# A change to a kernel

A Trainium2 kernel in raw Bass. Each change is traced through the code before it is run; then its result is given, and at the end why.

## The kernel

This version passes the check below. Parts that the changes do not touch are left out, as marked.

~~~python
from contextlib import ExitStack
import numpy as np
import concourse.bass as bass
from concourse import mybir
F32 = mybir.dt.float32
BF16 = mybir.dt.bfloat16
U16 = mybir.dt.uint16
I32 = mybir.dt.int32
ALU = mybir.AluOpType
ACT = mybir.ActivationFunctionType
AX = mybir.AxisListType
P = 128
# ... lines 13 to 23 left out
    def __init__(self, sem, per, credit=0):
        self.sem, self.per, self.credit = sem, per, credit
# ... lines 26 to 30 left out
def need(eng, signal, step, k):
    if isinstance(step, int) and signal.count(step, k) <= 0:
        return
    eng.wait_ge(signal.sem, signal.count(step, k))
# ... lines 35 to 38 left out
def shift(step, n):
    return Step(step.var, step.mul, step.add + n) if isinstance(step, Step) else step + n
# ... lines 41 to 56 left out
class FFNSignals:
    def __init__(self, sig, name, E):
        self.row = sig(name + "_row", 1)
# ... lines 60 to 67 left out
        self.y_add = sig(name + "_y_add", 1, credit=1)
        self.b2_add = sig(name + "_b2_add", E)
class MLPSignals:
    def __init__(self, sig, picks, slow):
        self.turned = sig("mlp_turned", 1)
        self.kept = sig("mlp_kept", 1)
        self.row = sig("mlp_row", 1)
# ... lines 75 to 80 left out
        self.pick = sig("mlp_pick", picks)
        self.check = sig("mlp_check", 1)
# ... lines 83 to 87 left out
        self.y_add = sig("mlp_y_add", 1, credit=1)
# ... lines 89 to 111 left out
def build(nc, x_in, w_attn, b_attn, w_proj, b_proj, w_gate, w_up, w_down,
          gate_w, gate_b, w1_in, b1_in, w2_in, b2_in, k_alibi, q_alibi, out, stop=None):
    B, S, D = x_in.shape
    H = k_alibi.shape[1]
    HD = D // H
    KC = D // P
    T = B * S // P
    TB = S // P
    E = w1_in.shape[0]
    I = w_gate.shape[0]
# ... lines 122 to 124 left out
    HT = D // P
# ... lines 126 to 135 left out
    with ExitStack() as ctx:
        def sem(name):
            return ctx.enter_context(nc.semaphore(name))
        def sig(name, per, credit=0):
            return Signal(sem(name), per, credit)
# ... lines 141 to 162 left out
        NBIAS = 3 * D + D + E * D
        bias3 = sb("bias3", [P, NBIAS], BF16)
        B_ATTN, B_PROJ, B_1 = 0, 3 * D, 4 * D
# ... lines 166 to 179 left out
        ones32 = sb("ones32", [P, P], F32)
# ... lines 181 to 196 left out
        failed = sb("failed", [P, 1], F32)
# ... lines 198 to 202 left out
        wqkv = sb("wqkv", [P, KC, 3 * D], F32)
        qk_tok = sb("qk_tok", [P, TB, 2 * D], F32)
        parts = sb("parts", [P, 2, 3, HT, S], BF16)
        resid = sb("resid", [P, 2, 2 * S], F32)
        gathered_end = at[0]
        wproj = sb("wproj", [P, KC, D], F32)
        actT = sb("actT", [P, KC, S], F32)
# ... lines 210 to 226 left out
        b_raw = sb("b_raw", [P, NBIAS], F32)
# ... lines 228 to 230 left out
        w1_sb = sb("w1_sb", [P, E, KC, D], F32)
        w2_sb = sb("w2_sb", [P, E, KC, D], F32)
# ... lines 233 to 235 left out
        hT = sb("hT", [P, 2, KC, P], F32, h_sb_at)
        funs = sb("funs", [P, 2, 3, D], F32)
        act_tok = sb("act_tok", [P, 2, 2, D], F32)
        aT = sb("aT", [P, 2, KC, P], F32)
# ... lines 240 to 243 left out
        wgT = sb("wgT", [P, KC, I], F32, region[0])
        wuT = sb("wuT", [P, KC, I], F32, region[1])
# ... lines 246 to 248 left out
        down_raw = sb("down_raw", [P, KC, I], F32, arena)
        assert 4 * KC * I <= 4 * E * KC * D
# ... lines 251 to 253 left out
        mlp_prod = sb("mlp_prod", [P, I], F32)
        mlp_flag = sb("mlp_flag", [P, I], BF16)
        at_prodT = max(at[0], 0)
        prodT = sb("prodT", [P, IC, P], F32, at_prodT)
# ... lines 258 to 264 stand in the diff
        stat = sig("stat", 2 * TB)
        rstd_ok = sig("rstd_ok", 2)
        h_ok = sig("h_ok", TB)
        hT_ps = sig("hT_ps", TB)
# ... lines 269 to 271 left out
        k_out = sig("k_out", TB)
        tr_ps = sig("tr_ps", 4)
        part1 = sig("part1", 4)
# ... lines 275 to 281 stand in the diff
        s_ps = sig("s_ps", NG)
        max_ok = sig("max_ok", 2 * NG)
        nm_cut = sig("nm_cut", 4)
# ... lines 285 to 298 left out
        norm2, norm3, norm4 = NormSignals(sig, "norm2"), NormSignals(sig, "norm3"), NormSignals(sig, "norm4")
        route1, route2 = RouteSignals(sig, "route1", E), RouteSignals(sig, "route2", E)
        ffn1, ffn2 = FFNSignals(sig, "ffn1", E), FFNSignals(sig, "ffn2", E)
# ... lines 302 to 309 stand in the diff
        out_v = out.rearrange("b (j p) d -> p (b j) d", p=P)
        gate_v = gate_row[:, :].rearrange("p (d e) -> p d e", e=E)
        bias1 = bias3[:, B_1:B_1 + E * D].rearrange("p (e n) -> p e n", e=E)
# ... lines 313 to 315 left out
        check_ps = ps[0:1, 7, 0:1]
        up_ps = ps[:, 3:6, :].rearrange("p b n -> p (b n)")[:, 0:I]
        ROW_BANK, CHECK_BANK, PROD_BANK, Y_BANK = 6, 7, (6, 7, 6), 7
        block = ctx.enter_context(nc.Block())
# ... lines 320 to 328 stand in the diff
            sp.dma_start(gate_row[:, :], gate_w.rearrange("d e -> (d e)").partition_broadcast(P)).then_inc(gate_in, 16)
            sp.dma_start(gate_bias[:, :], gate_b.partition_broadcast(P)).then_inc(gate_in, 16)
            sp.dma_start(b2_row[:, :, :].rearrange("p e n -> p (e n)"),
# ... lines 332 to 344 stand in the diff
                            sp.dma_start(
                                stack[HD * t:HD * t + HD, hs, :],
                                cuts[side, term[1 - side]].rearrange("(h d) t -> d h t", d=HD)[:, hs, :],
                            ).then_inc(scat[half].sem, 16)
            gather(0, -1)
            with sp.Fori(0, B - 1) as b:
                gather(b + 1, b)
            need(sp, qkv_ps, B - 1, 3 * TB)
# ... lines 353 to 361 stand in the diff
                sp.dma_start(raw[:, 0:I // P, :], w[0:full].rearrange("(c p) n -> p c n", p=P)).then_inc(mlp_w_in, 16)
                if full < I:
                    sp.dma_start(raw[0:I - full, I // P, :], w[full:I]).then_inc(mlp_w_in, 16)
            if stop == 0:
# ... lines 366 to 372 stand in the diff
                need(sp, ffn1.b2_add, T - 1, E)
                sp.dma_start(out_v, x_sb[:, :, :]).then_inc(out_done, 16)
                sp.wait_ge(out_done, 16)
                sp.wait_ge(mlp_w_in, 64)
                return
            need(sp, ffn1.pre, T - 1, 2)
# ... lines 379 to 390 stand in the diff
                sp.dma_start(out_v[:, n, :], x_sb[:, n, :]).then_inc(out_done, 16)
            sp.wait_ge(out_done, 16 * T)
        @block.gpsimd
        def _(pool):
# ... lines 395 to 400 left out
            def constants():
# ... lines 402 to 404 left out
                nc.gpsimd.memset(ones32[:, :], 1.0).then_inc(consts, 1)
# ... lines 406 to 419 left out
                nc.gpsimd.tensor_tensor(text[:, :], ones32[:, :], vision[:, :], ALU.subtract).then_inc(consts, 1)
# ... lines 421 to 424 left out
            def ln(b):
                need_apart(pool, stat, b, 2 * TB)
                nc.gpsimd.tensor_scalar(spread[:, :], moments[:, :, 1], EPS, None, ALU.add).then_inc(rstd_ok.sem, 1)
                need(pool, rstd_ok, b, 1)
# ... lines 429 to 435 stand in the diff
                                            parts[:, side, 1, 2 * pair:2 * pair + 2, :], ALU.subtract
                                            ).then_inc(part3.sem, 1)
            def values(b):
# ... lines 439 to 467 left out
            def take_row(ffn, n, i, before):
                need(pool, before.rows, n, 1)
                need_apart(pool, ffn.hT_ps, shift(n, -2), 1)
                nc.gpsimd.tensor_copy(h_cur[:, i, :], h_all[:, index(n), :]).then_inc(ffn.row.sem, 1)
# ... lines 472 to 482 left out
            ffn_pool(ffn1, norm2, norm3)
# ... lines 484 to 495 left out
            ffn_pool(ffn2, norm4, None)
        @block.scalar
        def _(act):
            act.sem_inc(route1.mag.sem, 1)
            act.sem_inc(route2.mag.sem, 1)
# ... lines 501 to 509 stand in the diff
                for j in range(TB):
                    need(act, hT_ps, b, j + 1)
                    nc.scalar.copy(actT[:, :, j * P:(j + 1) * P],
                                   work[j].rearrange("p (c t) -> p c t", c=KC)).then_inc(hT_ok.sem, 1)
                for j in range(TB):
                    need(act, qkv_ps, b, 3 * j + 1)
                    nc.scalar.mul(qk_tok[:, j, 0:D], work[j % 2], SCALE).then_inc(qv_out.sem, 1)
                    need(act, qkv_ps, b, 3 * j + 3)
                    nc.scalar.copy(v_stage[:, j, :], work[j % 2]).then_inc(qv_out.sem, 1)
            def maxima(b):
                need(act, nmT_ps, b, 1)
                nc.scalar.copy(nmaxT[0:MAX_PARTS * H, :],
                               work[0].bitcast(BF16)[0:MAX_PARTS * H, 0:S]).then_inc(nmT_ok.sem, 1)
                need(act, nmT_ok, b, 1)
                for m in range(MAX_PARTS):
                    act.dma_start(qst[SROWS + m:SROWS + m + 1, :, :],
# ... lines 526 to 532 stand in the diff
                    if f >= 1:
                        second_part(b, f - 1)
# ... lines 535 to 541 stand in the diff
            def attend(b):
                for g in range(NG):
                    need(act, sT_ps, b, g + 1)
                    if g >= 2:
# ... lines 546 to 548 left out
                for j in range(TB):
                    need(act, oT_ps, b, j + 1)
                    nc.scalar.copy(actT[:, :, j * P:(j + 1) * P],
                                   work[j].rearrange("p (c t) -> p c t", c=KC)).then_inc(oT_ok.sem, 1)
            def magnitudes(norm, route, step):
                need(act, norm.rows, step, 1)
                t = index(step)
                need(act, route.mag, shift(step, -1), 1)
                nc.scalar.activation(abs_junk[:, :], h_all[:, t, :], ACT.Abs,
                                     accum_out=abs_sum[:, bass.ds(t, 1)]).then_inc(route.mag.sem, 1)
            project(0)
            cut(0, range(4))
            with act.Fori(0, B - 1) as b:
                project(b + 1)
# ... lines 563 to 567 left out
            for t in range(T - 2 * TB):
                magnitudes(norm2, route1, t)
            attend(B - 1)
            for t in range(T - 2 * TB, T):
                magnitudes(norm2, route1, t)
            if stop == 0:
                return
            def route_act(route):
                need(act, route.shifted, 0, 1)
                nc.scalar.activation(tiny[:, 10, :], tiny[:, 0, :], ACT.Exp).then_inc(route.exp.sem, 1)
            def functions(ffn, n, i, s):
                need(act, ffn.pre, n, s + 1)
                need(act, ffn.mix, shift(n, -1), 4 * (s + 1))
# ... lines 581 to 584 left out
            def ffn_act_step(ffn, n, i, back, front, mid):
                if back:
                    for s in range(2):
                        need(act, ffn.aT_ps, shift(n, -2), s + 1)
                        nc.scalar.copy(aT[:, s, :, :], ps[:, 4 + s, :].rearrange("p (c t) -> p c t", c=KC)
                                       ).then_inc(ffn.aT.sem, 1)
                if front:
                    need(act, ffn.hT_ps, n, 1)
                    nc.scalar.copy(hT[:, i, :, :], ps[:, 7, :].rearrange("p (c t) -> p c t", c=KC)
                                   ).then_inc(ffn.hT.sem, 1)
                if mid:
                    functions(ffn, shift(n, -1), 1 - i, 1)
                if front:
# ... lines 598 to 606 left out
            route_act(route1)
            ffn_act(ffn1)
# ... lines 609 to 612 left out
            for u in range(3 * IC):
                need(act, mlp.turned, u, 1)
                c, n = u % IC, rows_of(u)
                if u < 2 * IC:
                    nc.scalar.copy((wgT, wuT)[u // IC][:, :, c * P:c * P + n],
                                   ps[:, u % 6, :].rearrange("p (c t) -> p c t", c=KC)[:, :, 0:n]
# ... lines 619 to 621 left out
            def gate_act(n, i):
                need(act, mlp.hT_ps, n, 1)
                nc.scalar.copy(hT[:, i, :, :], ps[:, ROW_BANK, :].rearrange("p (c t) -> p c t", c=KC)
                               ).then_inc(mlp.hT.sem, 1)
            def sizes(n):
                need(act, mlp.gate, n, 1)
                need(act, mlp.prod, shift(n, -1), 3)
                need(act, mlp.slow, shift(n, -1), SLOW)
# ... lines 630 to 633 left out
            def mlp_act_step(n, i, back, front):
                if front:
                    gate_act(shift(n, 1), 1 - i)
                if front:
                    sizes(shift(n, 1))
                if back:
                    magnitudes(norm4, route2, shift(n, -1))
# ... lines 641 to 647 left out
            magnitudes(norm4, route2, T - 1)
            if stop == 2:
                return
            route_act(route2)
            ffn_act(ffn2)
        @block.vector
        def _(dve):
            def ln(b, first):
# ... lines 656 to 663 left out
                    nc.vector.tensor_scalar(h_sb[:, j, :], x_sb[:, b * TB + j, :], moments[:, j, 0:1],
                                            rstd[:, j:j + 1], ALU.subtract, ALU.mult).then_inc(h_ok.sem, 1)
            def keys(b, j):
                need(dve, qkv_ps, b, 3 * j + 2)
# ... lines 668 to 674 stand in the diff
                    r = resid[:, f % 2, :].rearrange("p (h t) -> p h t", h=2)
                    nc.vector.tensor_tensor(r, work[f % 2].rearrange("p (h t) -> p h t", h=2),
                                            parts[:, side, 0, 2 * pair:2 * pair + 2, :],
                                            ALU.subtract).then_inc(res1.sem, 1)
# ... lines 679 to 699 left out
            def second_norm(b, j, part):
# ... lines 701 to 705 left out
                else:
                    logit_rows(norm2, route1, t)
# ... lines 708 to 743 left out
            def logit_rows(norm, route, step):
                need(dve, norm.rows, step, 1)
                t = index(step)
                for e in range(E):
                    need(dve, route.logit, step, e)
                    nc.vector.scalar_tensor_tensor(out=junk[:, :], in0=h_all[:, t, :], scalar=1.0,
                                                   in1=gate_v[:, 0:D, e], op0=ALU.mult, op1=ALU.mult,
                                                   accum_out=logits[:, t, e:e + 1]).then_inc(route.logit.sem, 1)
            def cut_bias(lo, hi, n):
                r = t = b_raw[0:65, lo:hi]
                nc.vector.tensor_copy(b_p1[0:65, lo:hi], r).then_inc(bias_cut, 1)
                dve.wait_ge(bias_cut, n + 1)
                nc.vector.tensor_tensor(t, r, b_p1[0:65, lo:hi], ALU.subtract).then_inc(bias_cut, 1)
                dve.wait_ge(bias_cut, n + 2)
                nc.vector.tensor_copy(b_p2[0:65, lo:hi], t).then_inc(bias_cut, 1)
                nc.vector.tensor_copy(bias3[0:1, lo:hi], b_p1[0:1, lo:hi]).then_inc(bias_cut, 1)
                dve.wait_ge(bias_cut, n + 3)
                nc.vector.tensor_copy(bias3[32:33, lo:hi], b_p2[32:33, lo:hi]).then_inc(bias_cut, 1)
                nc.vector.tensor_tensor(bias3[64:65, lo:hi], t[64:65], b_p2[64:65, lo:hi],
                                        ALU.subtract).then_inc(bias_cut, 1)
            nc.vector.memset(b_raw[0:65, :], 0.0).then_inc(bias_zero, 1)
            nc.vector.memset(bias3[0:65, :], 0.0).then_inc(bias_zero, 1)
            dve.sem_inc(x_add.sem, TB)
            dve.sem_inc(route1.logit.sem, 1)
            dve.sem_inc(route2.logit.sem, 1)
            dve.wait_ge(x_first, 16)
            ln(0, True)
            dve.wait_ge(bias_in, 48)
            dve.wait_ge(bias_zero, 2)
            cut_bias(B_ATTN, B_ATTN + 3 * D, 0)
# ... lines 774 to 779 left out
            dve.wait_ge(gate_in, 48)
# ... lines 781 to 796 left out
            def route_dve(route):
                done = [0]
                def link(ins):
                    done[0] += 1
                    ins.then_inc(route.chain.sem, 1)
                    dve.wait_ge(route.chain.sem, done[0])
                def row(i, n):
                    return tiny[:, i, 0:n]
                tt, ts = nc.vector.tensor_tensor, nc.vector.tensor_scalar
                need(dve, route.logit, T - 1, E)
                need(dve, route.sums, 0, 1)
                ratio, vis = row(3, B), row(4, B)
                link(ts(vis, ps[:, 6, 0:B], 1.0 / (VISION * D), 1e-8, ALU.mult, ALU.add))
                link(nc.vector.reciprocal(row(5, B), vis))
                link(nc.vector.scalar_tensor_tensor(out=ratio, in0=ps[:, 6, B:2 * B], scalar=1.0 / ((S - VISION) * D),
                                                    in1=row(5, B), op0=ALU.mult, op1=ALU.mult))
                rg = row(6, B * E).rearrange("p (b e) -> p b e", b=B)
# ... lines 814 to 816 left out
                lg = row(7, T * E).rearrange("p (t e) -> p t e", t=T)
                link(tt(lg.rearrange("p (b j) e -> p b j e", b=B), logits[:, :, :].rearrange("p (b j) e -> p b j e", b=B),
                        rg.unsqueeze(2).broadcast_to([P, B, TB, E]), ALU.add))
                link(nc.vector.tensor_reduce(row(8, T), lg, AX.X, ALU.max))
                tt(row(0, T * E).rearrange("p (t e) -> p t e", t=T), lg,
                   row(8, T).unsqueeze(2).broadcast_to([P, T, E]), ALU.subtract).then_inc(route.shifted.sem, 1)
                need(dve, route.exp, 0, 1)
                ex = row(10, T * E).rearrange("p (t e) -> p t e", t=T)
                link(nc.vector.tensor_reduce(row(8, T), ex, AX.X, ALU.add))
                link(nc.vector.reciprocal(row(11, T), row(8, T)))
                p = row(12, T * E).rearrange("p (t e) -> p t e", t=T)
                link(tt(p, ex, row(11, T).unsqueeze(2).broadcast_to([P, T, E]), ALU.mult))
                pf = p.rearrange("p (b j) e -> p b j e", b=B)[:, :, 0, :]
                ab, ac, bc = row(14, B), row(15, B), row(16, B)
# ... lines 831 to 833 left out
                rank = row(17, E * B).rearrange("p (e b) -> p e b", e=E)
# ... lines 835 to 839 left out
                sel = row(19, 2 * E * B)
                for s_ in range(2):
                    link(ts(sel[:, s_ * E * B:(s_ + 1) * E * B], row(17, E * B), float(s_), None, ALU.is_equal))
# ... lines 843 to 845 left out
                nc.vector.tensor_copy(row(20, T * E).bitcast(BF16)[:, 0:2 * E * B], sel).then_inc(route.rank.sem, 1)
                a, b, c = p[:, :, 0], p[:, :, 1], p[:, :, 2]
                top = row(13, 2 * T).rearrange("p (s t) -> p s t", s=2)
                link(tt(row(14, T), a, b, ALU.max))
                link(tt(row(15, T), a, b, ALU.min))
                link(tt(top[:, 0, :], row(14, T), c, ALU.max))
                link(tt(row(16, T), row(14, T), c, ALU.min))
                link(tt(top[:, 1, :], row(15, T), row(16, T), ALU.max))
                link(tt(row(17, T), top[:, 0, :], top[:, 1, :], ALU.add))
                link(ts(row(17, T), row(17, T), 1e-8, None, ALU.add))
                link(nc.vector.reciprocal(row(18, T), row(17, T)))
                link(tt(top, top, row(18, T).unsqueeze(1).broadcast_to([P, 2, T]), ALU.mult))
                need(dve, route.spread, 0, 1)
# ... lines 859 to 865 left out
                ts(coef[:, :, :, 2], coef[:, :, :, 2], 0.5, None, ALU.mult).then_inc(route.coef.sem, 1)
                need(dve, route.coef, 0, 1)
# ... lines 868 to 883 left out
            def finish(ffn, n, after, route):
# ... lines 885 to 887 left out
                nc.vector.tensor_tensor(x, ps[:, 6, :], x, ALU.add).then_inc(ffn.y_add.sem, 1)
                need(dve, ffn.y_add, n, 1)
# ... lines 890 to 895 left out
            def ffn_dve_step(ffn, n, i, after, back, front, mid):
                if mid:
                    mix(ffn, shift(n, -1), 1 - i, 1)
                if back:
                    finish(ffn, shift(n, -2), after, None)
                if front:
                    mix(ffn, n, i, 0)
            def ffn_dve(ffn, after):
                dve.sem_inc(ffn.y_add.sem, 1)
# ... lines 905 to 911 left out
            route_dve(route1)
            ffn_dve(ffn1, norm3)
            if stop == 1:
                return
            def search(n):
                k = [0]
                def link(ins):
                    ins.then_inc(mlp.pick.sem, 1)
                    k[0] += 1
                    need(dve, mlp.pick, n, k[0])
# ... lines 922 to 933 left out
                need_apart(dve, mlp.prodT_ps, shift(n, -1), 3)
                link(nc.vector.scalar_tensor_tensor(out=mlp_prod[:, :], in0=mlp_size[:, :], scalar=guess[:, :],
                                                    in1=mlp_size[:, :], op0=ALU.is_lt, op1=ALU.mult))
                need_apart(dve, mlp.pick, n, k[0])
# ... lines 938 to 940 left out
                need_apart(dve, mlp.pick, n, k[0])
# ... lines 942 to 947 left out
                link(nc.vector.tensor_scalar(failed[:, :], cut_count[:, :], float(KEEP), None, ALU.not_equal))
                assert k[0] == PICKS, (k[0], PICKS)
            def product(n):
# ... lines 951 to 955 left out
                need_apart(dve, mlp.check, n, 1)
                nc.vector.tensor_copy(failures[0:1, :], check_ps).then_inc(mlp.prod.sem, 1)
# ... lines 958 to 963 left out
            def search_bits(n):
# ... lines 965 to 996 left out
                                                    in1=mlp_flag[:, :], op0=ALU.is_le, op1=ALU.mult))
                link(nc.vector.scalar_tensor_tensor(out=mlp_flag[:, :], in0=mlp_size[:, :], scalar=cut,
                                                    in1=mlp_flag[:, :], op0=ALU.is_ge, op1=ALU.subtract))
# ... lines 1000 to 1009 stand in the diff
            dve.sem_inc(mlp.y_add.sem, 1)
            dve.wait_ge(bits_set, BITS + 17)
# ... lines 1012 to 1019 stand in the diff
                    need(dve, mlp.prodT_ps, n, k + 1)
                    chunks = min(4, IC - 4 * k)
                    if k == 2 and I % P:
# ... lines 1023 to 1028 left out
                        nc.vector.tensor_copy(prodT[0:m, IC - 1, :], ps[0:m, PROD_BANK[2], chunks * P:(chunks + 1) * P]
                                       ).then_inc(mlp.prodT.sem, 1)
            mlp_dve_step(0, 0, False)
            with dve.Fori(0, T // 2 - 1) as b:
# ... lines 1033 to 1039 stand in the diff
            ffn_dve(ffn2, None)
        @block.tensor
        def _(pe):
            def biased(out_ap, at_col, first):
                return nc.tensor.matmul(out_ap, ones16[0:65, :], bias3[0:65, at_col:at_col + D], start=first, stop=False)
            def turn_rows(b):
                need(pe, h_ok, b, TB)
                for j in range(TB):
                    need(pe, x_add, b - 2, j + 1)
                    for c in range(KC):
# ... lines 1050 to 1056 stand in the diff
                elif j == 0 and n == 1:
                    need(pe, hT_ok, b, 2)
                elif (j, n) in ((0, 2), (1, 1), (1, 2)):
                    need(pe, qv_out, b, {(0, 2): 1, (1, 1): 2, (1, 2): 3}[(j, n)])
# ... lines 1061 to 1079 stand in the diff
                    elif f == 1:
                        need(pe, qv_out, b, 4)
                    elif f == 2:
                        need(pe, res1, b, 1)
# ... lines 1084 to 1086 left out
                    for i in range(2):
                        for j in range(TB):
                            m = nc.tensor.transpose(
                                work[f % 2][:, i * S + j * P:i * S + (j + 1) * P],
                                qk_tok[:, j, side * D + (2 * pair + i) * P:side * D + (2 * pair + i + 1) * P],
                                ident[:, :])
                    m.then_inc(tr_ps.sem, 1)
            def masked(bank, mask, cols):
                return nc.tensor.matmul(cols, ident16[:, :], mask, start=True, stop=False, skip_group_check=True)
            def diagonal(mask, n):
                return mask[:, :].unsqueeze(1).broadcast_to([P, n, P])
            def scores(b, between):
                for g in range(NG):
# ... lines 1100 to 1104 left out
                    nc.tensor.matmul(sl[:, 0, :].rearrange("p (h k) -> p h k", h=G), ident16[:, :], diagonal(maskS, G),
                                     start=True, stop=False, skip_group_check=True)
                    for s in range(2):
                        nc.tensor.matmul(sl[:, 1 + s, :].rearrange("p (h k) -> p h k", h=2)[:, :, P:S], ident16[:, :],
                                         diagonal(maskS, 2), start=True, stop=False, skip_group_check=True)
                    for i in range(G):
                        h = g * G + i
                        nc.tensor.matmul(sl[:, 0, i * P:(i + 1) * P], qst[0:SROWS, h, 0:P],
                                         kst[0:SROWS, h, 0:P], start=False, stop=True, skip_group_check=True)
                        m = nc.tensor.matmul(sl[:, 1 + i // 2, (i % 2) * S:(i % 2 + 1) * S],
                                             qst[0:SROWS, h, P:S], kst[0:SROWS, h, :],
                                             start=False, stop=True, skip_group_check=True)
# ... lines 1117 to 1125 left out
            def scores_t(b, g):
# ... lines 1127 to 1129 left out
                nc.tensor.matmul(sl[:, 0, :].rearrange("p (h k) -> p h k", h=G), ident16[:, :], diagonal(maskT, G),
                                 start=True, stop=False, skip_group_check=True)
                for s in range(2):
                    nc.tensor.matmul(sl[:, 1 + s, :].rearrange("p (h k) -> p h k", h=2)[:, :, 0:P], ident16[:, :],
                                     diagonal(maskT, 2), start=True, stop=False, skip_group_check=True)
                for i in range(G):
                    h = g * G + i
                    nc.tensor.matmul(sl[:, 0, i * P:(i + 1) * P], kst[0:MROWS, h, P:S],
                                     qst[0:MROWS, h, P:S], start=False, stop=True, skip_group_check=True)
                    m = nc.tensor.matmul(sl[:, 1 + i // 2, (i % 2) * S:(i % 2 + 1) * S],
                                         kst[0:MROWS, h, 0:P], qst[0:MROWS, h, :],
                                         start=False, stop=True, skip_group_check=True)
                m.then_inc(sT_ps.sem, 1)
            def weigh(b, g):
                need(pe, exp_ok, b, g + 1)
                w = work[g % 2]
                for i in range(G):
                    h = g * G + i
                    nc.tensor.matmul(w[32 * i:32 * i + 2 * HD, 0:S], v_ones[:, 0, h, :],
                                     probsT[:, g % 2, D + i * S:D + (i + 1) * S],
                                     start=True, stop=False, tile_position=(0, 32 * i), skip_group_check=True)
                for i in range(G):
                    h = g * G + i
                    m = nc.tensor.matmul(w[32 * i:32 * i + 2 * HD, P:S], v_ones[:, 1, h, :],
                                         probsT[:, g % 2, i * P:(i + 1) * P],
                                         start=False, stop=True, tile_position=(0, 32 * i), skip_group_check=True)
                m.then_inc(pv_ps.sem, 1)
            def back(b, g):
# ... lines 1158 to 1162 left out
            def attend(b, last):
                need(pe, nm_in, b, nm_in.per)
                need(pe, v_copy, b, 1)
                for g in range(NG + 2):
# ... lines 1167 to 1177 left out
                    if g >= 2:
                        back(b, g - 2)
                need(pe, norm_ok, b, NG)
                for j in range(TB):
                    for c in range(KC):
# ... lines 1183 to 1185 left out
                for j in range(TB):
                    need(pe, oT_ok, b, j + 1)
                    for c in range(KC):
                        nc.tensor.matmul(work[j], actT[:, c, j * P:(j + 1) * P], wproj[:, c, :],
                                         start=(c == 0), stop=False)
                    nc.tensor.matmul(work[j], ones16[0:65, :], bias3[0:65, B_PROJ:B_PROJ + D],
# ... lines 1192 to 1199 stand in the diff
            pe.wait_ge(wproj_in, 16)
            pe.wait_ge(bias_cut, 12)
            with pe.Fori(0, B - 1) as b:
                def between(g):
                    if g == 0:
                        turn_rows(b + 1)
                    elif g <= 3 * TB:
                        project_part(b + 1, (g - 1) // 3, (g - 1) % 3)
# ... lines 1208 to 1217 left out
            def route_pe(route):
                need(pe, route.mag, T - 1, 1)
                first, second = abs_sum[:, 0:T:2], abs_sum[:, 1:T:2]
                nc.tensor.matmul(ps[:, 6, 0:B], vision[:, :], first, start=True, stop=True, skip_group_check=True)
                nc.tensor.matmul(ps[:, 6, B:2 * B], text[:, :], first, start=True, stop=False, skip_group_check=True)
                nc.tensor.matmul(ps[:, 6, B:2 * B], ones32[:, :], second, start=False, stop=True,
                                 skip_group_check=True).then_inc(route.sums.sem, 1)
# ... lines 1225 to 1231 stand in the diff
                        need(pe, ffn.mix, m, 4 * s + 4)
                        for c in range(KC):
                            last = nc.tensor.transpose(ps[:, 4 + s, c * P:(c + 1) * P],
                                                       act_tok[:, i, s, c * P:(c + 1) * P], ident[:, :])
                        last.then_inc(ffn.aT_ps.sem, 1)
                if front:
                    need(pe, ffn.row, n, 1)
                    for c in range(KC):
                        last = nc.tensor.transpose(ps[:, 7, c * P:(c + 1) * P], h_cur[:, i, c * P:(c + 1) * P],
                                                   ident[:, :])
                    last.then_inc(ffn.hT_ps.sem, 1)
                if back:
                    for s in range(2):
                        e = pe.value_load(experts[0:1, s, expert_of(m)], min_val=0, max_val=E - 1)
                        if s == 0:
                            need(pe, ffn.y_add, shift(m, -1), 1)
                        need(pe, ffn.aT, m, s + 1)
                        for c in range(KC):
                            last = nc.tensor.matmul(ps[:, 6, :], aT[:, s, c, :], w2_sb[:, e, c, :],
# ... lines 1251 to 1256 stand in the diff
                            need(pe, ffn.hT, n, 1)
                        for c in range(KC):
                            nc.tensor.matmul(ps[:, 2 * i + s, :], hT[:, i, c, :], w1_sb[:, e, c, :],
                                             start=(c == 0), stop=False)
                        nc.tensor.matmul(ps[:, 2 * i + s, :], ones16[0:65, :],
                                         bias1[0:65, e, :], start=False, stop=True).then_inc(ffn.pre.sem, 1)
            def expert_of(n):
                if isinstance(n, Step):
# ... lines 1265 to 1281 stand in the diff
                pe.wait_ge(mlp_w_in, 64)
                for u in range(3 * IC):
                    which, c = divmod(u, IC)
                    n = min(P, I - c * P)
                    if which == 2 and c == 0:
                        pe.wait_ge(down_in, 16)
                    need(pe, mlp.kept, u - 6, 1)
                    for k in range(KC):
# ... lines 1290 to 1297 left out
            def wide(first_bank, n_hT, w, signal):
                for q in range(0, I, D):
                    m = min(D, I - q)
                    for c in range(KC):
                        last = nc.tensor.matmul(ps[:, first_bank + q // D, 0:m], hT[:, n_hT, c, :], w[:, c, q:q + m],
                                                start=(c == 0), stop=(c == KC - 1))
                last.then_inc(signal.sem, 1)
            def mlp_turn_row(n, i):
                need(pe, mlp.row, n, 1)
                for c in range(KC):
                    last = nc.tensor.transpose(ps[:, ROW_BANK, c * P:(c + 1) * P],
                                               h_cur[:, i, c * P:(c + 1) * P], ident[:, :])
                last.then_inc(mlp.hT_ps.sem, 1)
            def mlp_gate(n, i):
# ... lines 1312 to 1330 stand in the diff
                    if k == 0 and front:
                        need(pe, mlp.hT, shift(n, 1), 1)
                    elif k == 2:
                        need(pe, mlp.prodT, n, 1)
                    for c in range(4 * k, min(4 * k + 4, IC)):
                        m = min(P, I - c * P)
                        last = nc.tensor.transpose(ps[0:m, PROD_BANK[k], (c - 4 * k) * P:(c - 4 * k + 1) * P],
                                                   mlp_prod[:, c * P:c * P + m], ident[:, :])
                    last.then_inc(mlp.prodT_ps.sem, 1)
                for c in range(IC):
                    m = min(P, I - c * P)
                    if c == 0:
                        need(pe, mlp.prodT, n, 2)
                    elif c == 8:
                        need(pe, mlp.prodT, n, 3)
                    elif c == IC - 1:
                        need(pe, mlp.prodT, n, 4)
                    last = nc.tensor.matmul(ps[:, Y_BANK, :], prodT[0:m, c, :], wdT[0:m, c, :],
                                            start=(c == 0), stop=(c == IC - 1))
                last.then_inc(mlp.y_ps.sem, 1)
            turn_weights()
            need(pe, mlp.kept, 3 * IC - 1, 1)
# ... lines 1353 to 1359 stand in the diff
                    mlp_pe_step(Step(b, 2, 2 + i), i, True)
            mlp_pe_step(T - 2, 0, True)
# ... lines 1362 to 1370 stand in the diff
def kernel(**inputs):
    import concourse.bacc as bacc
    from concourse.bass_utils import run_bass_kernel_spmd
    nc = bacc.Bacc("TRN2", target_bir_lowering=False, num_devices=1)
    arrays = {f"in_{name}": np.ascontiguousarray(inputs[name]) for name in _INS}
    B, S, D = arrays["in_" + _INS[0]].shape
# ... lines 1377 to 1383 left out
~~~

## The check

Each version is built for the chip and then run in the instruction-level simulator with its race detector on. The run must end, and the outputs must be finite and agree with the reference within bounds. A version can fail by a data race, a semaphore race, a deadlock, NaN or inf, wrong values, a read of memory that it has not written, or a refusal by the build. The simulator fills memory that was never written with NaN and refuses most reads of bytes that still belong to an earlier tile.

## Change 1, to the kernel above

~~~diff
--- before.py
+++ after.py
@@ -258,7 +258,8 @@
         assert at_prodT + 4 * IC * P <= region[0], (at_prodT + 4 * IC * P, region[0])
         ps = ctx.enter_context(nc.psum_tensor("ps", [P, 8, 512], F32))
         x_first, x_rest = sem("x_first"), sem("x_rest")
-        wqkv_in, wproj_in, alibi_in, bias_in = sem("wqkv_in"), sem("wproj_in"), sem("alibi_in"), sem("bias_in")
+        wqkv_in = [sem(f"wqkv_in{c}") for c in range(KC)]
+        wproj_in, alibi_in, bias_in = sem("wproj_in"), sem("alibi_in"), sem("bias_in")
         consts, ident_ok, bits_set = sem("consts"), sem("ident_ok"), sem("bits_set")
         bias_cut, bias_zero, bias_in2 = sem("bias_cut"), sem("bias_zero"), sem("bias_in2")
         Signal.waits = sem("waits")
@@ -275,7 +276,7 @@
         res1 = sig("res1", 4)
         part2 = sig("part2", 4)
         part3 = sig("part3", 4)
-        cuts_out = sig("cuts_out", 32)
+        cuts_out = sig("cuts_out", 16 * 12)
         scat = [sig(f"scat{half}", 16 * 2 * len(TERMS)) for half in range(2)]
         GHALF = NG // 2
         v_copy = sig("v_copy", 1)
@@ -302,8 +303,8 @@
         SLOW = 1 + 4 * BITS + 8
         PICKS = 1 + 3 * (PROBES - 1) + 10
         mlp = MLPSignals(sig, PICKS, SLOW)
-        gate_in, w12_in = sem("gate_in"), sem("w12_in")
-        mlp_w_in, down_in, w12_in2 = sem("mlp_w_in"), sem("down_in"), sem("w12_in2")
+        gate_in, w1_here, w2_here = sem("gate_in"), sem("w1_here"), sem("w2_here")
+        mlp_w_in, down_in, w1_back = sem("mlp_w_in"), sem("down_in"), sem("w1_back")
         out_done = sem("out_done")
         cuts = nc.dram_tensor("cuts", (2, 3, D, S), BF16, kind="Internal").ap()
         x_v = x_in.rearrange("b (j p) d -> p (b j) d", p=P)
@@ -320,9 +321,13 @@
         @block.sync
         def _(sp):
             sp.dma_start(x_sb[:, 0:TB, :], x_v[:, 0:TB, :]).then_inc(x_first, 16)
+            sp.wait_ge(bias_zero, 1)
+            for i in range(3):
+                sp.dma_start(b_raw[32 * i:32 * i + 1, B_ATTN:B_ATTN + 3 * D],
+                             b_attn.rearrange("(a n) -> a n", a=1)).then_inc(bias_in, 16)
             wa = w_attn.rearrange("(c p) n -> p c n", p=P)
             for c in range(KC):
-                sp.dma_start(wqkv[:, c, :], wa[:, c, :]).then_inc(wqkv_in, 16)
+                sp.dma_start(wqkv[:, c, :], wa[:, c, :]).then_inc(wqkv_in[c], 16)
             sp.dma_start(x_sb[:, TB:T, :], x_v[:, TB:T, :]).then_inc(x_rest, 16)
             sp.dma_start(kst[TROWS:MROWS, :, :].bitcast(U16), k_alibi).then_inc(alibi_in, 16)
             sp.dma_start(qst[TROWS:SROWS, :, :].bitcast(U16), q_alibi).then_inc(alibi_in, 16)
@@ -332,13 +337,16 @@
                          b2_in.rearrange("e n -> (e n)").partition_broadcast(P)).then_inc(gate_in, 16)
             sp.dma_start(wproj[:, :, :], w_proj.rearrange("(c p) n -> p c n", p=P)).then_inc(wproj_in, 16)
             def gather(b, before):
-                for side in range(2):
-                    need(sp, part3, b, 2 * side + 2)
-                    sp.dma_start(cuts[side].rearrange("m (g p) t -> p (m g) t", p=P),
-                                 parts[:, side, :, :, :].rearrange("p m g t -> p (m g) t")).then_inc(cuts_out.sem, 16)
-                need(sp, cuts_out, b, 32)
+                for f in range(4):
+                    side, pair = f % 2, f // 2
+                    half_rows = slice(pair * D // 2, (pair + 1) * D // 2)
+                    need(sp, part3, b, f + 1)
+                    for m in range(3):
+                        sp.dma_start(cuts[side, m, half_rows].rearrange("(g p) t -> p g t", p=P),
+                                     parts[:, side, m, 2 * pair:2 * pair + 2, :]).then_inc(cuts_out.sem, 16)
                 for half in range(2):
                     need(sp, sT_ps, before, (half + 1) * GHALF)
+                    need(sp, cuts_out, b, 16 * 6 * (half + 1))
                     hs = slice(half * H // 2, (half + 1) * H // 2)
                     for side, stack in enumerate((qst, kst)):
                         for t, term in enumerate(TERMS):
@@ -353,9 +361,9 @@
             for half in range(2):
                 need(sp, scat[half], B - 1, scat[half].per)
             for e in range(E):
-                sp.dma_start(w1_sb[:, e], w1_in[e].rearrange("(c p) n -> p c n", p=P)).then_inc(w12_in, 16)
+                sp.dma_start(w1_sb[:, e], w1_in[e].rearrange("(c p) n -> p c n", p=P)).then_inc(w1_here, 16)
             for e in range(E):
-                sp.dma_start(w2_sb[:, e], w2_in[e].rearrange("(c p) n -> p c n", p=P)).then_inc(w12_in, 16)
+                sp.dma_start(w2_sb[:, e], w2_in[e].rearrange("(c p) n -> p c n", p=P)).then_inc(w2_here, 16)
             need(sp, y_ps, B - 1, TB)
             full = I // P * P
             for raw, w in ((gate_raw, w_gate), (up_raw, w_up)):
@@ -366,7 +374,7 @@
                 need(sp, x_add, B - 1, TB)
                 sp.dma_start(out_v, x_sb[:, :, :]).then_inc(out_done, 16)
                 sp.wait_ge(out_done, 16)
-                sp.wait_ge(w12_in, 96)
+                sp.wait_ge(w2_here, 48)
                 sp.wait_ge(mlp_w_in, 64)
                 return
             if stop == 1:
@@ -379,12 +387,12 @@
             sp.dma_start(down_raw[:, :, :], w_down.rearrange("(c p) n -> p c n", p=P)).then_inc(down_in, 16)
             need(sp, mlp.turned, 3 * IC - 1, 1)
             for e in range(E):
-                sp.dma_start(w1_sb[:, e], w1_in[e].rearrange("(c p) n -> p c n", p=P)).then_inc(w12_in2, 16)
+                sp.dma_start(w1_sb[:, e], w1_in[e].rearrange("(c p) n -> p c n", p=P)).then_inc(w1_back, 16)
             if stop == 2:
                 need(sp, mlp.y_add, T - 1, 1)
                 sp.dma_start(out_v, x_sb[:, :, :]).then_inc(out_done, 16)
                 sp.wait_ge(out_done, 16)
-                sp.wait_ge(w12_in2, 48)
+                sp.wait_ge(w1_back, 48)
                 return
             for n in range(T):
                 need(sp, ffn2.b2_add, n, E)
@@ -429,7 +437,7 @@
                 nc.gpsimd.tensor_tensor(rstd[:, :], spread[:, :], neg_half[:, :], ALU.pow).then_inc(rstd_ok.sem, 1)
             def cut(b):
                 for f in range(4):
-                    side, pair = f // 2, f % 2
+                    side, pair = f % 2, f // 2
                     need(pool, part2, b, f + 1)
                     r = resid[:, f % 2, :].rearrange("p (h t) -> p h t", h=2)
                     nc.gpsimd.tensor_tensor(parts[:, side, 2, 2 * pair:2 * pair + 2, :], r,
@@ -501,9 +509,6 @@
             act.wait_ge(bias_zero, 1)
             for i in range(3):
                 row = b_raw[32 * i:32 * i + 1]
-                act.dma_start(row[:, B_ATTN:B_ATTN + 3 * D], b_attn.rearrange("(a n) -> a n", a=1)).then_inc(bias_in, 16)
-            for i in range(3):
-                row = b_raw[32 * i:32 * i + 1]
                 act.dma_start(row[:, B_PROJ:B_PROJ + D], b_proj.rearrange("(a n) -> a n", a=1)).then_inc(bias_in2, 16)
                 act.dma_start(row[:, B_1:B_1 + E * D], b1_in.rearrange("(a e) n -> a (e n)", a=1)).then_inc(bias_in2, 16)
             def project(b):
@@ -526,7 +531,7 @@
                                   nmaxT[m * H:(m + 1) * H, :]).then_inc(nm_in.sem, 16)
             def cut(b, fs):
                 for f in fs:
-                    side, pair = f // 2, f % 2
+                    side, pair = f % 2, f // 2
                     need(act, tr_ps, b, f + 1)
                     nc.scalar.copy(parts[:, side, 0, 2 * pair:2 * pair + 2, :],
                                    work[f % 2].rearrange("p (h t) -> p h t", h=2)).then_inc(part1.sem, 1)
@@ -535,7 +540,7 @@
                 if 3 in fs:
                     second_part(b, 3)
             def second_part(b, f):
-                side, pair = f // 2, f % 2
+                side, pair = f % 2, f // 2
                 need(act, res1, b, f + 1)
                 nc.scalar.copy(parts[:, side, 1, 2 * pair:2 * pair + 2, :],
                                resid[:, f % 2, :].rearrange("p (h t) -> p h t", h=2)).then_inc(part2.sem, 1)
@@ -668,7 +673,7 @@
                 nc.vector.tensor_copy(qk_tok[:, j, D:2 * D], work[1 - j % 2]).then_inc(k_out.sem, 1)
             def residues(b):
                 for f in range(4):
-                    side, pair = f // 2, f % 2
+                    side, pair = f % 2, f // 2
                     need(dve, part1, b, f + 1)
                     if f >= 2:
                         need(dve, part3, b, f - 1)
@@ -1000,10 +1005,11 @@
                 link(nc.vector.tensor_tensor(mlp_prod[:, :], mlp_s[:, :], up_ps, ALU.mult))
                 link(nc.vector.tensor_tensor(mlp_prod[:, :], mlp_prod[:, :], mlp_flag[:, :], ALU.mult))
                 assert k[0] == SLOW
-            def mlp_finish(n, i):
+            def mlp_add(n):
                 need(dve, mlp.y_ps, n, 1)
                 x = x_sb[:, index(n), :]
                 nc.vector.tensor_tensor(x, ps[:, Y_BANK, :], x, ALU.add).then_inc(mlp.y_add.sem, 1)
+            def mlp_finish(n):
                 need_apart(dve, mlp.y_add, n, 1)
                 norm(norm4, n)
                 logit_rows(norm4, route2, n)
@@ -1012,8 +1018,10 @@
             def mlp_dve_step(n, i, back):
                 search(n)
                 if back:
-                    mlp_finish(shift(n, -1), 1 - i)
+                    mlp_add(shift(n, -1))
                 product(n)
+                if back:
+                    mlp_finish(shift(n, -1))
                 keep_product(n)
             def keep_product(n):
                 for k in range(3):
@@ -1033,7 +1041,8 @@
                 for i in range(2):
                     mlp_dve_step(Step(b, 2, 1 + i), 1 - i, True)
             mlp_dve_step(T - 1, 1, True)
-            mlp_finish(T - 1, 1)
+            mlp_add(T - 1)
+            mlp_finish(T - 1)
             if stop == 2:
                 return
             route_dve(route2)
@@ -1050,7 +1059,7 @@
                         m = nc.tensor.transpose(work[j][:, c * P:(c + 1) * P],
                                                 h_sb[:, j, c * P:(c + 1) * P], ident[:, :])
                     m.then_inc(hT_ps.sem, 1)
-            def project_part(b, j, n, wait_bias=None):
+            def project_part(b, j, n, first=False):
                 w = work[(3 * j + n) % 2]
                 if j == 0 and n == 0:
                     need(pe, hT_ok, b, 1)
@@ -1061,19 +1070,17 @@
                 else:
                     need(pe, k_out, b, 1)
                 for c in range(KC):
+                    if first:
+                        pe.wait_ge(wqkv_in[c], 16)
                     nc.tensor.matmul(w, actT[:, c, j * P:(j + 1) * P], wqkv[:, c, n * D:(n + 1) * D],
                                      start=(c == 0), stop=False)
-                if wait_bias:
-                    wait_bias()
+                if first:
+                    pe.wait_ge(bias_cut, 6)
                 nc.tensor.matmul(w, ones16[0:65, :], bias3[0:65, B_ATTN + n * D:B_ATTN + (n + 1) * D],
                                  start=False, stop=True).then_inc(qkv_ps.sem, 1)
-            def project(b, wait_bias):
-                for j in range(TB):
-                    for n in range(3):
-                        project_part(b, j, n, wait_bias if (j, n) == (0, 0) else None)
             def turn(b, before, fs):
                 for f in fs:
-                    side, pair = f // 2, f % 2
+                    side, pair = f % 2, f // 2
                     if f == 0:
                         need(pe, qv_out, b, 3)
                         need(pe, k_out, b, 2)
@@ -1192,8 +1199,9 @@
                                      start=False, stop=True).then_inc(y_ps.sem, 1)
             pe.wait_ge(ident_ok, 4)
             turn_rows(0)
-            pe.wait_ge(wqkv_in, 16 * KC)
-            project(0, lambda: pe.wait_ge(bias_cut, 6))
+            for j in range(TB):
+                for n in range(3):
+                    project_part(0, j, n, first=(j == 0 and n == 0))
             pe.wait_ge(consts, 11)
             turn(0, -1, range(4))
             pe.wait_ge(alibi_in, 32)
@@ -1225,7 +1233,7 @@
                 need(pe, route.rank, 0, 1)
                 nc.tensor.matmul(ps[:, 6, 0:2 * E * B], first_row[:, :], tiny[:, 20, :].bitcast(BF16)[:, 0:2 * E * B],
                                  start=True, stop=True).then_inc(route.spread.sem, 1)
-            def ffn_pe_step(ffn, n, i, back, front):
+            def ffn_pe_step(ffn, n, i, back, front, weights=lambda: None):
                 m = shift(n, -2)
                 if back:
                     for s in range(2):
@@ -1251,6 +1259,7 @@
                                                     start=(s == 0 and c == 0), stop=(s == 1 and c == KC - 1))
                     last.then_inc(ffn.y_ps.sem, 1)
                 if front:
+                    weights()
                     for s in range(2):
                         e = pe.value_load(experts[0:1, s, expert_of(n)], min_val=0, max_val=E - 1)
                         if s == 0:
@@ -1265,17 +1274,17 @@
                     b = n.var + n.add // 2
                     return bass.ds(b, 1)
                 return slice(n // 2, n // 2 + 1)
-            def ffn_pe(ffn, route):
-                ffn_pe_step(ffn, 0, 0, False, True)
+            def ffn_pe(ffn, first_here, second_here):
+                ffn_pe_step(ffn, 0, 0, False, True, lambda: pe.wait_ge(first_here, 48))
                 ffn_pe_step(ffn, 1, 1, False, True)
+                pe.wait_ge(second_here, 48)
                 with pe.Fori(0, T // 2 - 1) as b:
                     for i in range(2):
                         ffn_pe_step(ffn, Step(b, 2, 2 + i), i, True, True)
                 ffn_pe_step(ffn, T, 0, True, False)
                 ffn_pe_step(ffn, T + 1, 1, True, False)
-            pe.wait_ge(w12_in, 96)
             route_pe(route1)
-            ffn_pe(ffn1, route1)
+            ffn_pe(ffn1, w1_here, w2_here)
             if stop == 1:
                 return
             def turn_weights():
@@ -1312,19 +1321,24 @@
                 need(pe, mlp.hT, n, 1)
                 need(pe, mlp.silu, shift(n, -1), 1)
                 wide(0, i, wgT, mlp.gate)
-            def mlp_pe_step(n, i, front):
+            def check(n):
+                need(pe, mlp.pick, n, PICKS)
+                need(pe, mlp.y_add, shift(n, -1), 1)
+                nc.tensor.matmul(check_ps, failed[:, :], ones32[:, 0:1], start=True, stop=True,
+                                 skip_group_check=True).then_inc(mlp.check.sem, 1)
+            def mlp_pe_step(n, i, front, early=True):
                 if front:
                     need(pe, mlp.prodT, shift(n, -1), 4)
                     mlp_turn_row(shift(n, 1), 1 - i)
                 need(pe, mlp.prod, shift(n, -1), 3)
                 need(pe, mlp.slow, shift(n, -1), SLOW)
                 wide(3, i, wuT, mlp.up)
-                need(pe, mlp.pick, n, PICKS)
-                need(pe, mlp.y_add, shift(n, -1), 1)
-                nc.tensor.matmul(check_ps, failed[:, :], ones32[:, 0:1], start=True, stop=True,
-                                 skip_group_check=True).then_inc(mlp.check.sem, 1)
+                if early:
+                    check(n)
                 if front:
                     mlp_gate(shift(n, 1), 1 - i)
+                if not early:
+                    check(n)
                 need(pe, mlp.prod, n, 3)
                 need(pe, mlp.slow, n, SLOW)
                 for k in range(3):
@@ -1353,7 +1367,7 @@
             need(pe, ffn1.y_add, T - 1, 1)
             mlp_turn_row(0, 0)
             mlp_gate(0, 0)
-            mlp_pe_step(0, 0, True)
+            mlp_pe_step(0, 0, True, early=False)
             mlp_pe_step(1, 1, True)
             with pe.Fori(0, T // 2 - 2) as b:
                 for i in range(2):
@@ -1362,9 +1376,8 @@
             mlp_pe_step(T - 1, 1, False)
             if stop == 2:
                 return
-            pe.wait_ge(w12_in2, 48)
             route_pe(route2)
-            ffn_pe(ffn2, route2)
+            ffn_pe(ffn2, w1_back, w2_here)
 _INS = ["L0_attn_a_hidden_states", "L0_attn_a_w_attn", "L0_attn_a_b_attn", "L0_attn_a_w_proj", "L0_attn_a_b_proj",
         "L0_attn_b_w_gate", "L0_attn_b_w_up", "L0_attn_b_w_down", "L0_ffn_gate_w", "L0_ffn_gate_b",
         "L0_ffn_w1", "L0_ffn_b1", "L0_ffn_w2", "L0_ffn_b2"]
~~~

### Trace

1. The diff, in order.
- `wqkv_in` becomes a list with one semaphore per chunk. `cuts_out` goes from 32 to 192 per batch.
- `w12_in` and `w12_in2` become `w1_here`, `w2_here` and `w1_back`.
- SP loads `b_attn` into `b_raw` after `bias_zero`. ACT loses those three loads.
- `gather`: 12 DMAs into `cuts`, one per (f, m). The full wait becomes one wait per half.
- SP weight loads and stop branches use the new names.
- `cut` (Pool, ACT), `second_part`, `residues` and `turn`: `side, pair = f % 2, f // 2`.
- DVE: `mlp_finish` splits into `mlp_add` and `mlp_finish`, and the latter moves after `product`.
- PE: `project_part` gets `first`, and `ffn_pe` gets two weight semaphores.
- PE: `check` becomes a function, placed late in MLP row 0 (bank 7).

2. Are the `b_raw` rows zeroed before the new SP loads? DVE issues `nc.vector.memset(b_raw[0:65, :], 0.0).then_inc(bias_zero, 1)` first, with no printed wait before it. SP waits for 1 before writing partitions 0, 32 and 64. The second increment comes from the later `bias3` memset on the same FIFO engine, so the value 1 comes from the `b_raw` memset. DVE then takes `bias_in` at 48, which is all three loads. ACT keeps its own `bias_zero` wait for the other columns. This closes.

3. Are the chunks of `wqkv` covered for every (j, n)? Part (0,0) runs `pe.wait_ge(wqkv_in[c], 16)` for each c before the matmul that reads chunk c. Each semaphore carries exactly one DMA, so 16 is its full count. The later parts follow on PE and read chunks already waited for. `bias_cut` at 6 stands before the first bias matmul, as before. No partial count is used here.

4. Is the new f order used by every party? f = 0, 1, 2, 3 now means (side, pair) = (0,0), (1,0), (0,1), (1,1). PE, ACT, DVE and Pool all use it. Does f = 1, which now reads K, have K ready? `turn` at f == 0 waits `need(pe, k_out, b, 2)`, both K token tiles, and `qv_out` at 3, which covers both Q tiles (increments 1 and 3). f == 1 waits `qv_out` at 4, which frees `work[1]` from the last V copy. The slots `work[f % 2]` and `resid[:, f % 2]` are indexed as before. This closes.

5. Do the `cuts` rows match? With D = 512 (one PSUM bank is 512 columns and `work` slices are D wide), `half_rows` is 0:256 for pair 0 and 256:512 for pair 1. The view `(g p) t -> p g t` is [128, 2, S], and `parts[:, side, m, 2*pair:2*pair+2, :]` is [128, 2, S]. Partitions lie in dim 0 on the SBUF side. Heads of half 0 are rows 0:256, written by f = 0 and 1. As data flow, half 0 depends on exactly the first six DMAs.

6. Does the wait for half 0 prove that those six landed? For b = 0:
- f = 0: `part3` at 1, three DMAs, up to 48.
- f = 1: `part3` at 2, three DMAs, up to 96.
- f = 2: `part3` at 3, three DMAs, up to 144.
- f = 3: `part3` at 4, three DMAs, up to 192.

Only after that loop comes `need(sp, cuts_out, b, 16 * 6 * (half + 1))`, which for half 0 is 96. No wait on `cuts_out` stands between the f = 1 DMAs and the f = 2 DMAs. All twelve can therefore be in flight on one semaphore when 96 is tested.

7. Could the SP queue order make 96 mean the first six? The Trainium skill's DMA page says that completion is not FIFO per issuing engine. Each DMA spreads over up to 16 engines that finish independently, and with two DMAs in flight on one semaphore a wait can be filled by the later one's early completions. Example: five early DMAs full (80), the sixth at 10, and 6 engine completions of an f = 2 DMA give 96. Part of K's third term is then not in DRAM. The `part3` waits for f = 2 and 3 prove that engines finished `parts`, not that a DMA landed.

8. Is something else ordering the first six? `need(sp, sT_ps, before, ...)` concerns the preceding batch, and for `gather(0, -1)` its count is not positive, so it is skipped. Nothing else stands between. SP then issues `sp.dma_start(stack[...], cuts[side, term[1 - side]]...[:, hs, :])` for half 0, reading those rows. The wait can be met by different sets of increments, and the DRAM read behind it lacks an order. The half 1 wait is 192, the full count, and is sound. For b = 1 the target is 192 + 96 = 288, with the same fault. The removed lines had waited for the full 32.

9. Remaining places, weights: `w1_here` at 48 is three experts' full count, waited before the first `w1_sb` matmul. `second_here` at 48 stands after front step 1, and the first back step, the first read of `w2_sb`, comes after it. In `ffn2`, `w1_back` is the full count of the reload. `w2_sb` is not reloaded; the printed assert `4 * KC * I <= 4 * E * KC * D` bounds `down_raw` by one expert weight array, while the placement of `arena` is left out.

10. MLP order: can the moved `mlp_finish` hang PE? PE `check(n)` needs `y_add(n-1)`. DVE issues `mlp_add(n-1)` after `search(n)` and before `product(n)`, so bank 7 is read before `check` overwrites it, and `product(n)` can then see its `check`. In row 0 the late `check(0)` follows `mlp_gate(1)`, which needs `hT` of row 1 and `silu` of row 0; the printed ACT order runs `gate_act` before `sizes`, so `hT` does not need `product(0)`. The Pool side of `norm4` is left out, so a cycle there can be neither shown nor excluded.

11. Weighing: the loads, weight waits and f order close on printed lines, and MLP has one unseen part. The `cuts_out` wait at 96 with 192 outstanding is met in the first `gather`, before attention. It is wrong on every schedule as a matter of ordering, whether or not the values happen to come out right. The forecast is a semaphore race on `cuts_out`, with the data race on `cuts` as the consequence behind it.

Verdict before the run: it fails with a semaphore race (chance of passing: 12 in 100).

### Result

The version failed with a semaphore race.

~~~text
SemaphoreRace: SP (I-173) waits for semaphore $129 cuts_out >= 96, which can be met by SP (I-157) (incremented it to 16), SP (I-158) (incremented it to 32), SP (I-159) (incremented it to 48), SP (I-161) (incremented it to 64), SP (I-162) (incremented it to 80), SP (I-163) (incremented it to 96) and also by SP (I-165) (incremented it to 112), SP (I-166) (incremented it to 128), SP (I-167) (incremented it to 144), SP (I-169) (incremented it to 160), SP (I-170) (incremented it to 176), SP (I-171) (incremented it to 192): on hardware the wait may pass after either.
~~~

## Trying a fix

Steps 6 to 8 found this fault. In the message, I-173 is the half 0 wait for `cuts_out >= 96`; I-157 to I-163 are the six DMAs of f = 0 and 1, and I-165 to I-171 the six of f = 2 and 3.

~~~diff
--- before.py
+++ after.py
@@ -342,4 +342,6 @@
                     half_rows = slice(pair * D // 2, (pair + 1) * D // 2)
                     need(sp, part3, b, f + 1)
+                    if f == 2:
+                        need(sp, cuts_out, b, 16 * 6)
                     for m in range(3):
                         sp.dma_start(cuts[side, m, half_rows].rearrange("(g p) t -> p g t", p=P),
@@ -347,5 +349,6 @@
                 for half in range(2):
                     need(sp, sT_ps, before, (half + 1) * GHALF)
-                    need(sp, cuts_out, b, 16 * 6 * (half + 1))
+                    if half == 1:
+                        need(sp, cuts_out, b, 16 * 12)
                     hs = slice(half * H // 2, (half + 1) * H // 2)
                     for side, stack in enumerate((qst, kst)):
~~~

At f = 2 only six DMAs of the batch are issued, so 96 is their full count; the later six are ordered after the wait, and 192 closes the batch. The first six depend on nothing later, so no deadlock is added, and no semaphore or space is needed. Half 0 reads follow the 96 wait on SP. The remaining risk is a second fault in the moved MLP steps, whose Pool and norm lines are left out. Chance of passing: 80 in 100.

The patched version passed the check.

In this run the race detector reported no race; the patched version was not run on a chip. The patch cures the fault but adds more order than needed: SP issues the DMAs of f = 2 and 3 only after the first six have landed, which gives up that overlap. Apart from this fault, the `stop == 0` branch on SP waits for `w2_here` but no longer for `w1_here`. Neither run reported on that branch.

## Why change 1 failed

The rule comes from the message and from the Trainium skill's DMA page: completion is not FIFO per issuing engine, and DMAs in flight on one semaphore can fill each other's count. Before the change, the wait was for 32, the full count of two DMAs, so every increment was needed. On a chip, the half 0 loads into `qst` and `kst` could read `cuts` rows not yet written (inferred, not run).

The trace in hindsight. Steps 6 and 7 decided it, and both hold: 96 is tested with 192 outstanding, and a mixed sum can reach it. Step 5 took D = 512 from the slice widths, since the shape is not printed. Step 9 left the placement of `arena` open and step 10 the Pool side of `norm4`. The failing run does not settle these, but the patched version keeps those lines and passes, which settles them for the check only. The trace named no second fault beyond the `cuts` data race that follows from the same wait, and the passing run shows none.

To carry over. When one wait for a group of DMAs is split into partial waits, check whether DMAs of the later part can raise the same semaphore before those of the earlier part have all landed. If so, give each part a semaphore of its own, or order the later DMAs after the partial wait or after the increments that it counts.
